# A change to a kernel

A Trainium2 kernel in raw Bass. Each change is traced through the code before it is run; then its result is given, and at the end why.

## The inputs

From the reference program:

~~~python
kernel_name = 'mk_vit_tower_d1_tok_img1024_r4_3bfeac'
~~~

The reference program's inputs, by name, type and shape:

~~~text
x: float32 [16, 4, 128, 256]
L0_tok_w1: float32 [32, 128]
L0_tok_b1: float32 [32]
L0_tok_w2: float32 [512, 32]
L0_tok_b2: float32 [512]
L0_attn_W_qkv: float32 [768, 256]
L0_attn_b_qkv: float32 [768]
L0_attn_W_o: float32 [256, 256]
L0_attn_b_o: float32 [256]
L0_ffn_gate_w: float32 [64, 256]
L0_ffn_gate_bias: float32 [64]
L0_ffn_eg_w: float32 [64, 128, 256]
L0_ffn_eu_w: float32 [64, 128, 256]
L0_ffn_ed_w: float32 [64, 256, 128]
L0_ffn_sg_w: float32 [256, 256]
L0_ffn_su_w: float32 [256, 256]
L0_ffn_sd_w: float32 [256, 256]
~~~

## The kernel

This version passes the check below. Parts that the changes do not touch are left out, as marked.

~~~python
import concourse.bass as bass
from concourse import mybir
from contextlib import ExitStack
F32 = mybir.dt.float32
BF16 = mybir.dt.bfloat16
I32 = mybir.dt.int32
ALU = mybir.AluOpType
ACT = mybir.ActivationFunctionType
AX = mybir.AxisListType.X
SP, PE, POOL = mybir.EngineType.SP, mybir.EngineType.PE, mybir.EngineType.Pool
SCALAR, VECTOR = mybir.EngineType.Activation, mybir.EngineType.DVE
P = 128
NB = 16
NG = 4
D = 256
KT = D // P
TOKENS = NB * P
HID = 32
HEADS, HD = 16, 16
GH = 4
NGRP = HEADS // GH
E, INTER, TOPK = 64, 128, 6
EG, TOPG = 8, 4
EPS = 1e-5
BIG = 3.0e38
NEG = -1.0e30
REGION = TOKENS + P
SLOTS = E * REGION
ROW = D + 2
W_AT, TO_AT = D, D + 1
NTILES = (TOKENS * TOPK - E) // P + E
U = 12
TURNS = -(-NTILES // U)
FULL = TOKENS * TOPK // P // U
NT = TURNS * U
NTAB = NT + 2
RING = 8
NY = 4
NFIN = 6
NROW = 4
TAIL_AHEAD = 2
DEAD = 20
NOWHERE = 1 << 30
WCOLS = KT * 2 * INTER + D
_at = 0
C_AT = {}
for _name, _n in (("ident", P), ("causal", P), ("before", P), ("half", 2), ("ebase", E),
                  ("dest", NB * TOPK), ("spill", 1 + NY), ("upto", E), ("tile", NTAB)):
    C_AT[_name] = (_at, _n)
    _at += _n
C_COLS = _at
def wait(eng, sem, n):
    if not isinstance(n, int) or n > 0:
        eng.wait_ge(sem, n)
def build(nc, x, w1t, b1, w2t, b2, wqkv, bqkv, wo, bo, gate, gbias, sgu, sd, wexp, const, out):
    ds = bass.ds
    slots_dram = nc.dram_tensor("slot_rows", (SLOTS + DEAD * P, ROW), F32, kind="Internal").ap()
    y_dram = nc.dram_tensor("y_rows", (TOKENS * TOPK + NY * P, D), F32, kind="Internal").ap()
    with ExitStack() as ctx:
        def sb(name, shape, dt=F32):
            return ctx.enter_context(nc.sbuf_tensor(name, shape, dt))
        def psum(name):
            return ctx.enter_context(nc.psum_tensor(name, [P, 512], F32))
        def sem(name):
            return ctx.enter_context(nc.semaphore(name))
        const_sb = sb("const_sb", [P, C_COLS])
        def c(name, rows=P):
            at, n = C_AT[name]
            return const_sb[0:rows, at:at + n]
        ident = c("ident")
        ident_b = sb("ident_b", [P, P], BF16)
        causal_b = sb("causal_b", [P, GH, P], BF16)
        before_b = sb("before_b", [P, P], BF16)
        ones_b = sb("ones_b", [P, P], BF16)
        upto_b = sb("upto_b", [E, E], BF16)
        w1_sb = sb("w1_sb", [P, HID])
        b1_sb = sb("b1_sb", [HID, 1])
        w2_sb = sb("w2_sb", [HID, NG, P])
# ... lines 79 to 115 left out
        ont = sb("ont", [P, KT, P])
        row = sb("row", [P, NROW - 2, TOPK, ROW])
        gth = sb("gth", [P, E])
        score = sb("score", [P, E])
        gmx = sb("gmx", [P, EG + TOPG])
        gmx8 = sb("gmx8", [P, 8])
        gmr = sb("gmr", [P, EG + TOPG])
        gsel = sb("gsel", [P, EG])
        masked = sb("masked", [P, 2, E + 2])
        top8 = sb("top8", [P, 8])
        topr = sb("topr", [P, E + 2])
        tsum = sb("tsum", [P, 1])
        tinv = sb("tinv", [P, 2])
        sel_b = sb("sel_b", [P, 2, E], BF16)
        selsum = sb("selsum", [P, E + 1], BF16)
        key0 = sb("key0", [P, E])
        key = sb("key", [P, E])
        key8 = sb("key8", [P, 8])
        wraw = sb("wraw", [P, TOPK])
        wjunk = sb("wjunk", [P, TOPK, E])
        slot_ix = sb("slot_ix", [P, NROW, TOPK], I32)
        cnt_i = sb("cnt_i", [E, 2], I32)
        n_f = sb("n_f", [E, 1])
        n_first = sb("n_first", [1, 1])
        nt_f = sb("nt_f", [E, 4])
        nt_b = sb("nt_b", [E, 1], BF16)
        cum = sb("cum", [E, 1])
        past = sb("past", [E, NTAB])
        tab = sb("tab", [1, 5, NTAB])
        tabf = sb("tabf", [1, NTAB + 1])
        tab_i = sb("tab_i", [1, NTAB, 4], I32)
        rank_i = sb("rank_i", [1, NTAB], I32)
        slot_i = sb("slot_i", [1, NTAB + U], I32)
        live = sb("live", [1, TURNS + 1])
        last_turn = sb("last_turn", [1, 1], I32)
        wring = sb("wring", [P, RING, WCOLS])
        xring = sb("xring", [P, U, ROW])
        y = sb("y", [P, NY, D])
        pads = sb("pads", [P, 1 + NY, ROW])
        early_rows = xring[:].rearrange("p (i k) n -> p i k n", k=TOPK)
        def row_of(img):
            n = img % NROW
            return row[:, n, :, :] if n < NROW - 2 else early_rows[:, n - NROW + 2, :, :]
        spare = wring[:].rearrange("p r n -> p (r n)")
        junk = spare[:, 0:NG * D]
        flat = x_sb[:].rearrange("p b g d -> p (b g d)")
        x2t_all = x_sb[:].rearrange("p b g d -> p (b g) d")
        at = NB * D
        sth = flat[:, at:at + 2 * 2 * D].rearrange("p (m n) -> p m n", m=2)
        at += 2 * 2 * D
        sht = flat[:, at:at + 4 * 2 * D].rearrange("p (t m n) -> p t m n", t=2, m=2)
        at += 4 * 2 * D
        fin_sb = flat[:, at:at + NFIN * TOPK * D].rearrange("p (i k n) -> p i k n", k=TOPK, n=D)
        xt = prob[:, :, 0:KT, :]
        silu, hm, ht = probt[:, :, 0, :], probt[:, :, 1, :], probt[:, :, 2, :]
        ps = [psum(f"ps{i}") for i in range(8)]
        psQ, psO, psA, psX, psC = ps[0:4], ps[4], ps[5], ps[6], ps[7]
        psS, psT = ps[0:2], ps[2:4]
        psG, psU, psD, psL = ps[0:2], ps[2:4], ps[4:6], ps[4:8]
        s = {}
        def S(name):
            if name not in s:
                s[name] = sem(name)
            return s[name]
        weights_in = {name: S(f"{name}_in") for name in ("w1", "b1", "w2", "b2", "wqkv", "bqkv", "wo", "bo", "gbias",
                                                         "gate", "sgu", "sd")}
        const_in = S("const_in")
        x_in = [S(f"x_in{i}") for i in range(7)]
        for name in ("consts_ready", "sum_act", "sum_dve", "tok_chain", "tok_hid", "tok_tanh",
                     "tok_h", "bv_spread", "bv_projected", "bias_joined", "tok_w", "tok_shift", "tok_exp",
                     "mix_chain", "ln1_done", "xn_transposed", "xnt_ready", "qk_done", "q_ready", "k_ready",
                     "qk_bias", "v_done", "v_ready", "scores_done", "nmax_ready", "exp_done",
                     "prob_transposed", "probt_ready", "pv_done", "ot_ready", "ot_turned", "c2_chain", "o_ready",
                     "o_transposed", "ont_ready", "bias_added", "proj_done", "ln_chain", "x2_ready", "var_ready", "root_ready", "var_eps", "half_set",
                     "x2_transposed", "x2t_ready", "gate_done", "gate_tanh", "g_chain", "score_read", "sel_ready",
                     "pos_done", "key_read", "d_chain", "pool_step", "gu_done", "gu_silu", "sh_chain", "counted",
                     "shared_done", "h2_ready", "row_ready", "t_chain", "t_count", "t_cum", "t_past", "t_rows",
                     "tab_ready", "xt_done", "xt_ready",
                     "up_done", "silu_done", "h_ready", "h_turned", "ht_ready", "down_done", "pads_zero", "pads_ready", "y_ready",
                     "fin_half", "fin_pair", "fin_ready"):
            S(name)
        scattered = [S(f"scattered{i}") for i in range(NROW)]
        padded = S("padded")
        w_in = [S(f"w_in{q}") for q in range(U)]
        xt_in = [S(f"xt_in{q}") for q in range(U)]
        y_out = [S(f"y_out{a}") for a in range(NY)]
        stored = S("stored")
        fin_in = [S(f"fin_in{j}") for j in range(NFIN)]
        block = ctx.enter_context(nc.Block())
        def image_loop(eng, step, first, last):
            for b in range(first, last + 1):
                step(b, b % 2)
        PARTS = ((0, 1), (1, 4), (4, 8), (8, 12), (12, NB))
        PART_AT = {0: 2, 3: 3, 7: 4}
        ACT_SUMS = {-3: (0, 1, 2), -1: (4, 5), 0: (8,), 1: (9,), 2: (10, 11), 3: (12,), 4: (13,), 5: (14,), 6: (15,)}
        DVE_SUMS = {-3: (3,), -1: (6, 7)}
        def part_at(part):
            bank, col = ((psA, 0), (psX, 0), (psC, 0), (psC, E), (psC, E))[part]
            n = PARTS[part][1] - PARTS[part][0]
            return bank[0:HID, col:col + n], bank[:, col:col + NG * n]
        TABLES = 4
        MUL_AT = {2: 1, 8: 2, 13: 3}
        def has(b, lo=0, hi=NB - 1):
            return not isinstance(b, int) or lo <= b <= hi
        def tile_loop(eng, engine, step, first, drain):
            for t in range(first, 0):
                step(0, t, t, False)
            for i in range(FULL):
                for q in range(U):
                    step(i, q, U * i + q, False)
            last = eng.value_load(last_turn[0:1, 0:1], min_val=FULL - 1, max_val=TURNS - 1)
            with eng.Fori(FULL, TURNS) as i:
                with eng.If(i < last + 1):
                    for q in range(U):
                        step(i, q, U * i + q, False)
            for q in range(drain):
                step(last + 1, q, U * last + (U + q), True)
            return last
        def loaded(src, engine, most):
            why = "the table's making bounds it for any counts"
            _, vals = nc.values_load_multi_w_load_instructions(src, engines=[engine], min_val=0, max_val=max(most),
                                                               skip_runtime_bounds_check_because=why)
            return [nc.s_assert_within(v, 0, m, skip_runtime_bounds_check_because=why)
                    for v, m in zip(vals, most)]
        @block.sync
        def _(sp):
            def load_image(j):
                sp.dma_start(x_sb[:, j, :, :], x[j].rearrange("g c d -> c g d")).then_inc(x_in[j], 16)
            load_image(0)
            sp.dma_start(w1_sb[:], w1t).then_inc(weights_in["w1"], 16)
            sp.dma_start(b1_sb[:], b1).then_inc(weights_in["b1"], 16)
            sp.dma_start(w2_sb[:], w2t).then_inc(weights_in["w2"], 16)
            sp.dma_start(b2_sb[:], b2).then_inc(weights_in["b2"], 16)
            load_image(1)
            sp.dma_start(const_sb[:], const).then_inc(const_in, 16)
            load_image(2)
            load_image(3)
            sp.dma_start(wqkv_sb[:], wqkv).then_inc(weights_in["wqkv"], 16)
            sp.dma_start(bqkv_sb[:], bqkv).then_inc(weights_in["bqkv"], 16)
            sp.dma_start(wo_sb[:], wo).then_inc(weights_in["wo"], 16)
            sp.dma_start(bo_sb[:], bo.to_broadcast([P, D])).then_inc(weights_in["bo"], 16)
            for j in range(1, 4):
                sp.dma_start(x_sb[:, 4 * j:4 * j + 4, :, :].rearrange("p b g d -> p (b g) d"),
                             x[4 * j:4 * j + 4].rearrange("b g c d -> c (b g) d")).then_inc(x_in[3 + j], 16)
            sp.dma_start(gbias_sb[:], gbias.to_broadcast([P, E])).then_inc(weights_in["gbias"], 16)
            sp.dma_start(gate_sb[:], gate).then_inc(weights_in["gate"], 16)
            sp.dma_start(sgu_sb[:], sgu).then_inc(weights_in["sgu"], 16)
            sp.dma_start(sd_sb[:], sd).then_inc(weights_in["sd"], 16)
            sp.wait_ge(S("pads_ready"), 1)
            sp.dma_start(slots_dram[0:SLOTS, :].rearrange("(e r) n -> r e n", e=E)[0:P],
                         pads[:, 0:1, :].to_broadcast([P, E, ROW])).then_inc(padded, 16)
            for k in range(0, DEAD, NY):
                sp.dma_start(slots_dram[SLOTS + k * P:SLOTS + (k + NY) * P, :].rearrange("(a r) n -> r a n", a=NY),
                             pads[:, 1:1 + NY, :]).then_inc(padded, 16)
            sp.wait_ge(padded, 16 + 16 * (DEAD // NY))
            for n in range(NROW):
                sp.wait_ge(scattered[n], 16 * TOPK * NB // NROW)
            sp.wait_ge(S("tab_ready"), TABLES)
            def load_tile(i, q, t, tail):
                u, uq = t + 1, (q + 1) % U
                at, slot, ex, fresh = loaded(tab_i[0:1, ds(u, 1), :].rearrange("p a b -> p (a b)"), SP,
                                             (SLOTS + (DEAD - 1) * P, RING - 1, E - 1, 1))
                wait(sp, S("down_done"), u - RING + 1)
                sp.dma_start(wring[:, ds(slot, 1), :], wexp[ds(ex, 1)].rearrange("a p d -> p a d"),
                             cond=fresh).then_inc(w_in[uq], 16)
                wait(sp, y_out[uq % NY], 16 * (U // NY * (i + (q + 1) // U - 1) + uq // NY + 1))
                sp.dma_start(xring[:, uq, :], slots_dram[ds(at, P), :]).then_inc(xt_in[uq], 16)
            last = tile_loop(sp, SP, load_tile, -1, 0)
            sp.wait_ge(xt_in[0], 16 * last + 32)
            sp.wait_ge(w_in[0], 16 * last + 32)
            for a in range(NY):
                sp.wait_ge(y_out[a], 16 * (U // NY) * last + 16 * (U // NY))
            for b in range(NB):
                wait(sp, S("fin_ready"), b - NFIN + 1)
                sp.dma_start(fin_sb[:, b % NFIN, :, :].rearrange("p k d -> p (k d)"),
                             y_dram[b * P * TOPK:(b + 1) * P * TOPK, :].rearrange(
                                 "(p k) d -> p (k d)", k=TOPK)).then_inc(fin_in[b % NFIN], 16)
        @block.gpsimd
        def _(pool):
            pool.wait_ge(const_in, 16)
            nc.gpsimd.memset(pads[:], 0.0).then_inc(S("pads_zero"), 1)
            pool.wait_ge(S("pads_zero"), 1)
            nc.gpsimd.tensor_copy(pads[:, :, TO_AT:TO_AT + 1].rearrange("p a o -> p (a o)").bitcast(I32),
                                  c("spill").bitcast(I32)).then_inc(S("pads_ready"), 1)
            def roots(lo, hi, n):
                nc.gpsimd.tensor_scalar(rv[:, lo:hi], mv[:, lo:hi, 1], EPS, None, ALU.add).then_inc(S("var_eps"), 1)
                pool.wait_ge(S("var_eps"), n)
                nc.gpsimd.tensor_tensor(rs[:, lo:hi], rv[:, lo:hi], minus_half[:, lo:hi], ALU.pow).then_inc(
                    S("root_ready"), 1)
            nc.gpsimd.memset(minus_half[:], -0.5).then_inc(S("half_set"), 1)
            pool.wait_ge(S("half_set"), 1)
            for n in range(2):
                pool.wait_ge(S("var_ready"), n + 1)
                roots(n, n + 1, n + 1)
            pool.wait_ge(S("bias_joined"), 1)
            def step(b, par):
                v, e = b + 1, b - 3
                def scatter(choices):
                    for k in choices:
                        nc.gpsimd.indirect_dma_start(
                            out=slots_dram,
                            out_offset=bass.IndirectOffsetOnAxis(ap=slot_ix[:, e % NROW, k:k + 1], axis=0),
                            in_=row_of(e)[:, k, :], in_offset=None).then_inc(scattered[e % NROW], 16)
                if has(v):
                    pool.wait_ge(S("ln1_done"), v + 1)
                    nc.gpsimd.tensor_tensor(h_all[:, v, :], h_all[:, v, :], bo_sb[:], ALU.add).then_inc(
                        S("bias_added"), 1)
                ahead = TAIL_AHEAD if b == NB else 0
                if ahead:
                    pool.wait_ge(S("row_ready"), e + 1)
                    scatter(range(ahead))
                if -2 < b <= NB:
                    pool.wait_ge(S("var_ready"), b + 4 if b < 0 else 2 * b + 4 if b <= 12 else b + 16)
                    roots(0 if has(b + 3) else 1, 2 if has(b - 1) else 1, b + 4)
                if has(e):
                    pool.wait_ge(S("row_ready"), e + 1)
                    pool.sem_inc(S("pool_step"), 1)
                    scatter(range(ahead, TOPK))
            image_loop(pool, step, -2, NB + 2)
            pool.wait_ge(S("tab_ready"), TABLES)
            def scatter_tile(i, q, t, tail):
                a = q % NY
                turn = U // NY * i + q // NY
                pool.wait_ge(S("y_ready"), t + 1)
                wait(pool, y_out[a], 16 * turn)
                pool.sem_inc(S("pool_step"), 1)
                nc.gpsimd.indirect_dma_start(
                    out=y_dram,
                    out_offset=bass.IndirectOffsetOnAxis(ap=xring[:, q, TO_AT:TO_AT + 1].bitcast(I32), axis=0),
                    in_=y[:, a, :], in_offset=None, bounds_check=TOKENS * TOPK + NY * P - 1,
                    oob_is_err=False).then_inc(y_out[a], 16)
            tile_loop(pool, POOL, scatter_tile, 0, 0)
        @block.scalar
        def _(act):
            summed = [0]
            def sum_image(b):
                act.wait_ge(x_in[min(b, 3 + b // 4)], 16)
                if summed[0]:
                    act.wait_ge(S("sum_act"), summed[0])
                summed[0] += 1
                nc.scalar.activation(junk, x_sb[:, b, :, :].rearrange("p g d -> p (g d)"), ACT.Identity,
                                     accum_out=xsum[:, b:b + 1]).then_inc(S("sum_act"), 1)
            def mixing_tanh(part):
                lo, hi = PARTS[part]
                act.wait_ge(S("tok_hid"), 2 * part + 1)
                nc.scalar.activation(gel[:, 3, lo:hi], gel[:, 2, lo:hi], ACT.Tanh, scale=0.7978845608028654).then_inc(
                    S("tok_tanh"), 1)
            def mixing_exp(part):
                lo, hi = PARTS[part]
                act.wait_ge(S("tok_shift"), part + 1)
                nc.scalar.activation(wexpd[:, lo:hi, :], wshift[:, lo:hi, :], ACT.Exp).then_inc(S("tok_exp"), 1)
            sum_image(0)
            mixing_tanh(0)
            sum_image(1)
            mixing_exp(0)
            sum_image(2)
            def shared_silu(j):
                for m in range(2):
                    act.wait_ge(S("gu_done"), 4 * j + m + 1)
                    wait(act, S("sh_chain"), 2 * (j - 1) + m + 1)
                    nc.scalar.activation(sth[:, m, :], psG[m][:], ACT.Silu).then_inc(S("gu_silu"), 1)
            def step(b, par):
                a, v, cc, d, q = b + 2, b + 1, b - 1, b - 2, 1 - par
                if b == 1:
                    mixing_exp(2)
                def exp(img, g):
                    n, sp = NGRP * img + g, g % 2
                    act.wait_ge(S("nmax_ready"), n + 1)
                    wait(act, S("prob_transposed"), n - 1)
                    for j in range(GH):
                        last = nc.scalar.activation(prob[:, sp, j, :], psQ[g][:, j * P:(j + 1) * P], ACT.Exp,
                                                    bias=nmax[:, g, j:j + 1])
                    last.then_inc(S("exp_done"), 1)
                def turn(g):
                    n, sp = NGRP * b + g, g % 2
                    act.wait_ge(S("prob_transposed"), n + 1)
                    wait(act, S("pv_done"), n - 1)
                    nc.scalar.copy(probt[:, sp].rearrange("p a k -> p (a k)"), psQ[g][:]).then_inc(
                        S("probt_ready"), 1)
                def keys(m):
                    for half in range(2):
                        last = nc.scalar.activation(kpair[:, par, m, half, :], psA[:, (2 + m) * P:(3 + m) * P],
                                                    ACT.Identity, bias=bk_half[:, m, half:half + 1],
                                                    scale=c("half")[:, half:half + 1])
                    last.then_inc(S("k_ready"), 1)
                def queries(m):
                    nc.scalar.activation(qt[:, par, m, :], psA[:, m * P:(m + 1) * P], ACT.Identity,
                                         bias=bq_small[:, m:m + 1], scale=HD ** -0.5).then_inc(S("q_ready"), 1)
# ... lines 404 to 414 left out
                for img in ACT_SUMS.get(b, ()):
                    sum_image(img)
                if b > 1 and b - 1 in PART_AT:
                    mixing_exp(PART_AT[b - 1])
                if has(d):
# ... lines 420 to 456 left out
                if b in PART_AT:
                    mixing_tanh(PART_AT[b])
                if isinstance(b, int) and b == NB + 1:
                    shared_silu(0)
            image_loop(act, step, -2, NB + 1)
            act.wait_ge(S("tab_ready"), TABLES)
            nc.scalar.activation(silu[:, 0, :], silu[:, 1, :], ACT.Silu)
            def tile_step(i, q, t, tail):
                u = t + 1
                if not tail:
                    act.wait_ge(S("xt_done"), u + 1)
                    wait(act, S("up_done"), u - 1)
                    nc.scalar.copy(xt[:, (q + 1) % 2].rearrange("p a k -> p (a k)"),
                                   psT[(q + 1) % 2][:, 0:D]).then_inc(S("xt_ready"), 1)
                if has(t, 0, NT) and not tail:
                    act.wait_ge(S("up_done"), t + 1)
                    wait(act, S("h_ready"), t - 1)
                    nc.scalar.activation(silu[:, q % 2, :], psS[q % 2][:, 0:INTER], ACT.Silu).then_inc(
                        S("silu_done"), 1)
                if has(t - 1, 0, NT):
                    act.wait_ge(S("h_turned"), t)
                    wait(act, S("down_done"), t - 2)
                    nc.scalar.copy(ht[:, (q + 1) % 2, :], ps[4 + (q + 1) % 2][:, 0:P]).then_inc(S("ht_ready"), 1)
            tile_loop(act, SCALAR, tile_step, -1, 1)
            for j in range(1, 4):
                shared_silu(j)
# ... lines 483 to 487 left out
        def _(dve):
            tok = [0]
            def link(ins, chain, base, count):
                count[0] += 1
                ins.then_inc(S(chain), 1)
                dve.wait_ge(S(chain), base + count[0])
            def start(chain):
                dve.sem_clear(S(chain))
                return [0]
            nc.vector.memset(ones_b[:], 1.0)
            nc.vector.memset(selsum[:, 0:E], 0.0)
            nc.vector.memset(selsum[:, E:E + 1], float(DEAD - NY))
            nc.vector.memset(gmx[:, EG:], BIG)
            nc.vector.memset(masked[:, :, E:], BIG)
# ... lines 502 to 506 left out
            def sum_image(b):
                dve.wait_ge(x_in[min(b, 3 + b // 4)], 16)
                nc.vector.reduce_sum(xsum[:, b:b + 1], x_sb[:, b, :, :].rearrange("p g d -> p (g d)"),
                                     axis=AX).then_inc(S("sum_dve"), 1)
            def lk(ins):
                link(ins, "tok_chain", 0, tok)
            def hidden(part):
                lo, hi = PARTS[part]
                at = part_at(part)[0]
                dve.wait_ge(weights_in["b1"], 16)
                dve.wait_ge(S("tok_h"), part + 1)
                g = [gel[:, k, lo:hi] for k in range(5)]
                lk(nc.vector.tensor_scalar(g[0], at, 1.0 / D, b1_sb[:, 0:1], ALU.mult, ALU.add))
                lk(nc.vector.tensor_tensor(g[1], g[0], g[0], ALU.mult))
                lk(nc.vector.tensor_scalar(g[1], g[1], 0.044715, 1.0, ALU.mult, ALU.add))
                nc.vector.tensor_tensor(g[2], g[0], g[1], ALU.mult).then_inc(S("tok_hid"), 1)
            def constants():
                dve.wait_ge(const_in, 16)
                nc.vector.tensor_copy(ident_b[:], ident)
                for k in range(GH):
                    nc.vector.tensor_copy(causal_b[:, k, :], c("causal"))
                nc.vector.tensor_copy(before_b[:], c("before"))
                nc.vector.tensor_copy(upto_b[:], c("upto", E)).then_inc(S("consts_ready"), 1)
            def gelu(part):
                lo, hi = PARTS[part]
                g = [gel[:, k, lo:hi] for k in range(5)]
                dve.wait_ge(S("tok_tanh"), part + 1)
                nc.vector.scalar_tensor_tensor(out=g[4], in0=g[3], scalar=1.0, in1=g[0],
                                               op0=ALU.add, op1=ALU.mult).then_inc(S("tok_hid"), 1)
            def shift(part):
# ... lines 537 to 540 left out
                lk(nc.vector.scalar_tensor_tensor(
                    out=wtok[:, lo:hi, :], in0=at.rearrange("p (g b) -> p b g", g=NG), scalar=0.5,
                    in1=b2_sb[:].unsqueeze(1).to_broadcast([P, n, NG]), op0=ALU.mult, op1=ALU.add))
                lk(nc.vector.tensor_reduce(wsm[:, 0, lo:hi], wtok[:, lo:hi, :], axis=AX, op=ALU.max))
                nc.vector.tensor_tensor(wshift[:, lo:hi, :], wtok[:, lo:hi, :],
                                        wsm[:, 0, lo:hi].unsqueeze(2).to_broadcast([P, n, NG]),
                                        ALU.subtract).then_inc(S("tok_shift"), 1)
            def weights(part):
                lo, hi = PARTS[part]
                n = hi - lo
                dve.wait_ge(S("tok_exp"), part + 1)
                lk(nc.vector.tensor_reduce(wsm[:, 1, lo:hi], wexpd[:, lo:hi, :], axis=AX, op=ALU.add))
                lk(nc.vector.reciprocal(wsm[:, 2, lo:hi], wsm[:, 1, lo:hi]))
                lk(nc.vector.tensor_tensor(wtok[:, lo:hi, :], wexpd[:, lo:hi, :],
                                           wsm[:, 2, lo:hi].unsqueeze(2).to_broadcast([P, n, NG]), ALU.mult))
# ... lines 556 to 560 left out
            def image(t, img):
                return t[:, ds(img, 1), :].rearrange("p a d -> p (a d)")
            def mix(a, g):
                hb = image(h_all, a)
                xg = x_sb[:, ds(a, 1), g, :].rearrange("p a d -> p (a d)")
                wg = wtok[:, ds(a, 1), g:g + 1].rearrange("p a d -> p (a d)")
                if g == 0:
                    dve.sem_clear(S("mix_chain"))
                    nc.vector.tensor_scalar(hb, xg, wg, None, ALU.mult).then_inc(S("mix_chain"), 1)
                    return
                dve.wait_ge(S("mix_chain"), g)
                nc.vector.scalar_tensor_tensor(out=hb, in0=xg, scalar=wg, in1=hb, op0=ALU.mult,
                                               op1=ALU.add).then_inc(S("mix_chain"), 1)
            def apply(src, dst, which):
                return nc.vector.tensor_scalar(dst, src, mv[:, which, 0:1], rs[:, which:which + 1],
                                               ALU.subtract, ALU.mult)
            def nmax_of(b, g):
                dve.wait_ge(S("scores_done"), NGRP * b + g + 1)
                nc.vector.tensor_reduce(nmax[:, g, :], psQ[g][:].rearrange("p (a k) -> p a k", a=GH), axis=AX,
                                        op=ALU.max, negate=True).then_inc(S("nmax_ready"), 1)
            o3 = psX[:].rearrange("p (h d) -> p h d", d=2 * HD)
            def den_of(cc):
                dve.wait_ge(S("ot_turned"), cc + 1)
                nc.vector.reciprocal(rden[:], o3[:, :, HD:HD + 1].rearrange("p h o -> p (h o)")).then_inc(
                    S("c2_chain"), 1)
            def normalise(cc):
                dve.wait_ge(S("c2_chain"), cc + 1)
                wait(dve, S("o_transposed"), cc)
                nc.vector.tensor_tensor(o_sb[:].rearrange("p (h d) -> p h d", d=HD), o3[:, :, 0:HD],
                                        rden[:].unsqueeze(2).to_broadcast([P, HEADS, HD]), ALU.mult).then_inc(
                    S("o_ready"), 1)
            ROUTE = 12
            def route(d, q, k):
# ... lines 594 to 599 left out
                if k == 1:
                    dve.wait_ge(S("score_read"), d + 1)
                else:
                    dve.wait_ge(S("g_chain"), k - 1)
                mk = masked[:, q, :]
                def done(ins):
                    ins.then_inc(S("g_chain"), 1)
                if k == 1:
                    done(nc.vector.tensor_reduce(gmx[:, 0:EG], score[:].rearrange("p (g e) -> p g e", g=EG),
                                                 axis=AX, op=ALU.max))
                elif k == 2:
                    done(nc.vector.max(gmx8[:], gmx[:]))
# ... lines 612 to 623 left out
                elif k == 8:
                    nc.vector.tensor_scalar(sel_b[:, q, :], topr[:, 0:E], -BIG, None, ALU.is_equal).then_inc(
                        S("sel_ready"), 1)
                    done(nc.vector.reduce_sum(tsum[:], top8[:, 2:8], axis=AX))
                elif k == 9:
                    done(nc.vector.tensor_scalar(tsum[:], tsum[:], 1e-8, None, ALU.add))
                elif k == 10:
                    done(nc.vector.reciprocal(tinv[:, q:q + 1], tsum[:]))
                elif k == 11:
                    at = C_AT["dest"][0]
                    done(nc.vector.tensor_copy(
                        row_of(d)[:, :, TO_AT:TO_AT + 1].rearrange("p k o -> p (k o)").bitcast(I32),
                        const_sb[:, ds(at + TOPK * d, TOPK)].bitcast(I32)))
                elif k == ROUTE:
                    pass
            def place(d, q, k):
# ... lines 640 to 651 left out
                elif k == 3:
                    dve.wait_ge(S("d_chain"), 2)
                    nc.vector.tensor_scalar(slot_ix[:, d % NROW, :], key8[:, 0:TOPK], 1.0, None, ALU.subtract)
                elif k == 4:
                    nc.vector.tensor_tensor(wjunk[:], key[:].unsqueeze(1).to_broadcast([P, TOPK, E]),
                                            key8[:, 0:TOPK].unsqueeze(2).to_broadcast([P, TOPK, E]),
                                            ALU.is_equal).then_inc(S("d_chain"), 1)
                elif k == 5:
                    dve.wait_ge(S("d_chain"), 3)
                    nc.vector.tensor_tensor(wjunk[:], wjunk[:], masked[:, q, 0:E].unsqueeze(1).to_broadcast([P, TOPK, E]),
                                            ALU.mult).then_inc(S("d_chain"), 1)
                elif k == 6:
                    dve.wait_ge(S("d_chain"), 4)
                    nc.vector.reduce_sum(wraw[:], wjunk[:], axis=AX).then_inc(S("d_chain"), 1)
                elif k == 7:
                    dve.wait_ge(S("d_chain"), 5)
                    nc.vector.tensor_scalar(row_of(d)[:, :, W_AT:W_AT + 1].rearrange("p k o -> p (k o)"), wraw[:],
                                            tinv[:, q:q + 1], None, ALU.mult).then_inc(S("row_ready"), 1)
            def shared_mul(j):
                for m in range(2):
                    dve.wait_ge(S("gu_silu"), 2 * j + m + 1)
                    dve.wait_ge(S("gu_done"), 4 * j + 3 + m)
                    wait(dve, S("shared_done"), 4 * (j - 1))
                    nc.vector.tensor_tensor(sht[:, j % 2, m, :], sth[:, m, :], psU[m][:], ALU.mult).then_inc(
                        S("sh_chain"), 1)
            def shared_out(j):
                for n in range(4):
                    hb = h_all[:, 4 * j + n, :]
                    dve.wait_ge(S("shared_done"), 4 * j + n + 1)
                    nc.vector.tensor_tensor(hb, hb, psD[n % 2][:, 0:D], ALU.add).then_inc(S("h2_ready"), 1)
            def step(b, par):
# ... lines 683 to 717 left out
                if b == 0:
                    hidden(2)
                lo, hi = 0 if has(a) else 1, 2 if has(cc) else 1
                ln = [0]
                def norm_step(ins):
                    ins.then_inc(S("ln_chain"), 1)
                    ln[0] += 1
# ... lines 725 to 761 left out
                if has(cc):
                    dve.wait_ge(S("root_ready"), b + 4)
                    wait(dve, scattered[cc % NROW], 16 * TOPK * (cc // NROW))
                    apply(image(h_all, cc).unsqueeze(1).to_broadcast([P, TOPK, D]), row_of(cc)[:, :, 0:D], 1).then_inc(S("x2_ready"), 1)
                if b in PART_AT:
                    gelu(PART_AT[b])
                if b > 1 and b - 1 in PART_AT:
                    weights(PART_AT[b - 1])
            def first_norm(n):
                mix(n, 0)
                for g in range(1, NG):
                    mix(n, g)
                dve.wait_ge(S("mix_chain"), NG)
                nc.vector.bn_stats(st[:, n, :], image(h_all, n)).then_inc(S("ln_chain"), 1)
                dve.wait_ge(S("ln_chain"), n + 1)
                nc.vector.bn_aggr(mv[:, n, :], st[:, n, :]).then_inc(S("var_ready"), 1)
            def first_apply(n):
                dve.wait_ge(S("root_ready"), n + 1)
                apply(image(h_all, n), xn[:, n, :], n).then_inc(S("ln1_done"), 1)
# ... lines 781 to 801 left out
            def lt(ins):
                link(ins, "t_chain", 0, tn)
# ... lines 804 to 811 left out
            nc.vector.tensor_copy(nt_b[:], nt_f[:, 1:2]).then_inc(S("t_rows"), 1)
            dve.wait_ge(S("t_cum"), 1)
            lt(nc.vector.tensor_copy(cum[:], psX[0:E, 0:1]))
            nc.vector.tensor_scalar(past[:], c("tile", E), cum[:, 0:1], None, ALU.is_ge).then_inc(S("t_rows"), 1)
            dve.wait_ge(S("t_past"), 1)
            ex, before, rank = (psX[0:1, k * NTAB:(k + 1) * NTAB] for k in range(3))
            lt(nc.vector.tensor_tensor(tab[:, 1, :], c("tile", 1), before, ALU.subtract))
            lt(nc.vector.tensor_scalar(tab[:, 1, :], tab[:, 1, :], float(P), None, ALU.mult))
            lt(nc.vector.scalar_tensor_tensor(out=tab[:, 4, :], in0=psC[0:1, 0:NTAB], scalar=n_first[:, 0:1],
                                              in1=tab[:, 1, :], op0=ALU.add, op1=ALU.subtract))
            lt(nc.vector.scalar_tensor_tensor(out=tab[:, 2, :], in0=ex, scalar=float(REGION), in1=tab[:, 4, :],
                                              op0=ALU.mult, op1=ALU.add))
            lt(nc.vector.tensor_scalar(tab[:, 3, :], tab[:, 2, :], float(SLOTS + (DEAD - 1) * P), None, ALU.min))
            nc.vector.tensor_copy(tab_i[:, :, 0], tab[:, 3, :]).then_inc(S("tab_ready"), 1)
            nc.vector.tensor_scalar(tab_i[:, :, 2], ex, float(E - 1), None, ALU.min).then_inc(S("tab_ready"), 1)
            lt(nc.vector.tensor_copy(rank_i[:], rank))
            lt(nc.vector.tensor_copy(tabf[:, 1:NTAB + 1], rank))
            nc.vector.tensor_single_scalar(tab_i[:, :, 1], rank_i[:], RING - 1, ALU.bitwise_and)
            lt(nc.vector.tensor_single_scalar(slot_i[:, 2:NTAB + 2], rank_i[:], RING - 1, ALU.bitwise_and))
            nc.vector.tensor_tensor(tab_i[:, :, 3], tabf[:, 1:NTAB + 1], tabf[:, 0:NTAB],
                                    ALU.not_equal).then_inc(S("tab_ready"), 1)
            lt(nc.vector.tensor_scalar(live[:], psX[0:1, 0:NTAB:U][:, 0:TURNS + 1], float(E), None, ALU.is_lt))
            lt(nc.vector.reduce_sum(live[:, 0:1], live[:, 0:TURNS], axis=AX))
            nc.vector.tensor_scalar(last_turn[:], live[:, 0:1], -1.0, None, ALU.add).then_inc(S("tab_ready"), 1)
            dve.wait_ge(S("tab_ready"), TABLES)
            shared_mul(0)
            shared_out(0)
            def tile_step(i, q, t, tail):
                if not tail:
                    dve.wait_ge(xt_in[q], 16 * i + 16)
                    dve.wait_ge(S("silu_done"), t + 1)
                    wait(dve, S("h_turned"), t - 1)
                    nc.vector.tensor_tensor(hm[:, q % 2, :], silu[:, q % 2, :], psS[q % 2][:, INTER:2 * INTER],
                                            ALU.mult).then_inc(S("h_ready"), 1)
                v, a = t - 2, (q - 2) % NY
                if has(v, 0, NT):
                    dve.wait_ge(S("down_done"), t - 1)
                    turn = U // NY * i + (q - 2) // NY
                    wait(dve, y_out[a], 16 * turn)
                    nc.vector.tensor_scalar(y[:, a, :], ps[6 + q % 2][:, 0:D],
                                            xring[:, (q - 2) % U, W_AT:W_AT + 1], None,
                                            ALU.mult).then_inc(S("y_ready"), 1)
            tile_loop(dve, VECTOR, tile_step, 0, 2)
            for b in range(NB + 2):
                if b in MUL_AT:
                    shared_mul(MUL_AT[b])
                if b < NB:
                    f = fin_sb[:, b % NFIN, :, :]
                    dve.wait_ge(fin_in[b % NFIN], 16 * (b // NFIN) + 16)
                    nc.vector.tensor_tensor(f[:, 0:3, :], f[:, 0:3, :], f[:, 3:6, :], ALU.add).then_inc(
                        S("fin_half"), 1)
                if b >= 2:
                    f = fin_sb[:, (b - 2) % NFIN, :, :]
                    dve.wait_ge(S("fin_pair"), 2 * (b - 2) + 2)
                    nc.vector.tensor_tensor(h_all[:, b - 2, :], f[:, 0, :], f[:, 2, :], ALU.add).then_inc(
                        S("fin_ready"), 1)
                if 1 <= b <= NB:
                    f = fin_sb[:, (b - 1) % NFIN, :, :]
                    dve.wait_ge(S("fin_half"), b)
                    nc.vector.tensor_tensor(f[:, 0, :], f[:, 0, :], f[:, 1, :], ALU.add).then_inc(S("fin_pair"), 1)
                    if b - 1 < 4:
                        dve.wait_ge(S("h2_ready"), b)
                        rest = h_all[:, b - 1, :]
                    else:
                        dve.wait_ge(S("shared_done"), b)
                        rest = psL[(b - 1) % 4][:, 0:D]
                    nc.vector.tensor_tensor(f[:, 2, :], f[:, 2, :], rest, ALU.add).then_inc(S("fin_pair"), 1)
        @block.tensor
        def _(pe):
            def mm(*a, **k):
                return nc.tensor.matmul(*a, **k)
            def both(dst, lhs, rhs):
                for k in range(KT):
                    last = mm(dst, lhs(k), rhs(k), start=k == 0, stop=k == KT - 1)
                return last
            def mixing_in(part):
                lo, hi = PARTS[part]
                at = part_at(part)[0]
                pe.wait_ge(weights_in["w1"], 16)
                for name, sums in (("sum_act", ACT_SUMS), ("sum_dve", DVE_SUMS)):
                    pe.wait_ge(S(name), sum(img < hi for part_of in sums.values() for img in part_of))
                mm(at, w1_sb[:], xsum[:, lo:hi], start=True, stop=True).then_inc(S("tok_h"), 1)
            def mixing_out(part):
                lo, hi = PARTS[part]
                n, at = hi - lo, part_at(part)[1]
                pe.wait_ge(weights_in["w2"], 16)
                pe.wait_ge(S("tok_hid"), 2 * part + 2)
                for g in range(NG):
                    last = mm(at[:, g * n:(g + 1) * n], w2_sb[:, g, :], gel[:, 4, lo:hi], start=True, stop=True)
                last.then_inc(S("tok_w"), 1)
# ... lines 902 to 905 left out
            def shared_up(j, m):
                pe.wait_ge(S("x2t_ready"), 4 * j + 4)
                x4 = x2t_all[:, 4 * j:4 * j + 4, :]
                both((psG + psU)[m][:], lambda k: sgu_sb[:, k, m * P:(m + 1) * P],
                     lambda k: x4[:, :, k * P:(k + 1) * P]).then_inc(S("gu_done"), 1)
            def shared_down(j):
                pe.wait_ge(S("sh_chain"), 2 * j + 2)
                for n in range(4):
                    wait(pe, S("h2_ready"), 4 * j + n - 1)
                    both(psD[n % 2][:, 0:D], lambda k: sht[:, j % 2, k, n * P:(n + 1) * P],
                         lambda k: sd_sb[:, k, :]).then_inc(S("shared_done"), 1)
            FIRST_CHUNK = {(NB, 2): 0, (NB, 3): 1, (NB + 1, 2): 2, (NB + 2, 1): 3}
            def shared_between(b, k):
                part = FIRST_CHUNK.get((b, k)) if isinstance(b, int) else None
                if part is not None:
                    shared_up(0, part)
            def step(b, par):
# ... lines 923 to 944 left out
                def turn(g):
                    n, sp = NGRP * b + g, g % 2
                    pe.wait_ge(S("exp_done"), n + 1)
                    for j in range(GH):
                        last = nc.tensor.transpose(psQ[g][:, j * P:(j + 1) * P], prob[:, sp, j, :], ident)
                    last.then_inc(S("prob_transposed"), 1)
                def pv(g):
                    n, sp = NGRP * b + g, g % 2
                    pe.wait_ge(S("probt_ready"), n + 1)
                    if g == 0:
                        pe.wait_ge(S("v_ready"), b + 1)
                        wait(pe, S("ot_ready"), b)
                    for j in range(GH):
                        last = mm(psO[32 * j:32 * j + 32, g * P:(g + 1) * P], vaug[:, par, 2 * g + j % 2 + 8 * (j // 2), :],
                                  probt[:, sp, j, :], start=True, stop=True)
                    last.then_inc(S("pv_done"), 1)
                def two(dst, src, done):
                    for k in range(KT):
                        last = nc.tensor.transpose(dst[:, k * P:(k + 1) * P], src[:, k * P:(k + 1) * P], ident)
                    last.then_inc(S(done), 1)
                def project():
                    for m in (2, 3, 0, 1):
                        last = both(psA[:, m * P:(m + 1) * P], lambda k: wqkv_sb[:, k, m * P:(m + 1) * P],
                                    lambda k: xnt[:, par, k, :])
                    last.then_inc(S("qk_done"), 1)
# ... lines 970 to 1000 left out
                if has(cc):
                    pe.wait_ge(S("o_ready"), cc + 1)
                    wait(pe, S("key_read"), e + 1)
                    if has(e) and b in PART_AT:
                        pe.wait_ge(S("tok_hid"), 2 * PART_AT[b] + 1)
                    if has(e) and b - 1 in PART_AT:
                        pe.wait_ge(S("tok_shift"), PART_AT[b - 1] + 1)
                    two(psC, o_sb, "o_transposed")
# ... lines 1009 to 1042 left out
                if b == -2:
                    pe.wait_ge(S("bv_spread"), 1)
                    pe.wait_ge(weights_in["wo"], 16)
                    both(psC[:, 0:D], lambda k: bv_wide[:, k, :], lambda k: wo_sb[:, k, :]).then_inc(
                        S("bv_projected"), 1)
                if b == 0:
                    mixing_out(2)
            image_loop(pe, step, -2, NB + 2)
            pe.wait_ge(S("counted"), NB)
            pe.wait_ge(S("key_read"), NB)
            mm(psX[0:E, 0:1], selsum[:, 0:E], ones_b[:, 0:1], start=True, stop=True)
            mm(psX[0:E, 1:2], selsum[:, 1:E + 1], ones_b[:, 0:1], start=True, stop=True)
            mm(psX[0:1, E:2 * E], ones_b[:, 0:1], selsum[:, 0:E], start=True, stop=True).then_inc(S("t_count"), 1)
            pe.wait_ge(S("t_rows"), 1)
            mm(psX[0:E, 0:1], upto_b[:], nt_b[:], start=True, stop=True).then_inc(S("t_cum"), 1)
            pe.wait_ge(S("t_rows"), 2)
            for k in range(3):
                mm(psX[0:1, k * NTAB:(k + 1) * NTAB], nt_f[:, k:k + 1], past[:], start=True, stop=True)
            mm(psC[0:1, 0:NTAB], nt_f[:, 3:4], past[:], start=True, stop=True).then_inc(S("t_past"), 1)
            shared_down(0)
            pe.wait_ge(S("tab_ready"), TABLES)
            pe.wait_ge(S("h2_ready"), 4)
            slots = {}
            def tile_step(i, q, t, tail):
                u = t + 1
                if not tail:
                    uq = (q + 1) % U
                    pe.wait_ge(xt_in[uq], 16 * (i + (q + 1) // U) + 16)
                    wait(pe, S("xt_ready"), u - 1)
                    for k in range(KT):
                        last = nc.tensor.transpose(psT[uq % 2][:, k * P:(k + 1) * P],
                                                   xring[:, uq, k * P:(k + 1) * P], ident)
                    last.then_inc(S("xt_done"), 1)
                def slot_of(first, n):
                    row_at = slot_i[0:1, ds(first + 2, n)]
                    return loaded(row_at, PE, (RING - 1,) * n)
                if q <= 0:
                    slots.clear()
                    if q == 0:
                        slots.update(zip((-2, -1, 0), slot_of(t - 2, 3)))
                if has(t, 0, NT) and not tail:
                    pe.wait_ge(S("xt_ready"), t + 1)
                    pe.wait_ge(w_in[q], 16 * i + 16)
                    wait(pe, S("h_ready"), t - 1)
                    both(psS[q % 2][:, 0:2 * INTER], lambda k: xt[:, q % 2, k, :],
                         lambda k: wring[:, ds(slots[q], 1), k * 2 * INTER:(k + 1) * 2 * INTER]).then_inc(
                        S("up_done"), 1)
                    if q + 1 < U:
                        slots[q + 1], = slot_of(t + 1, 1)
                v = t - 1
                if has(v, 0, NT) and not (tail and q):
                    vq = (q - 1) % 2
                    pe.wait_ge(S("h_ready"), v + 1)
                    wait(pe, S("ht_ready"), v - 1)
                    nc.tensor.transpose(ps[4 + vq][:, 0:P], hm[:, vq, :], ident).then_inc(S("h_turned"), 1)
                v = t - 2
                if has(v, 0, NT):
                    vq = q % 2
                    pe.wait_ge(S("ht_ready"), v + 1)
                    wait(pe, S("y_ready"), v - 1)
                    mm(ps[6 + vq][:, 0:D], ht[:, vq, :], wring[:, ds(slots[q - 2], 1), KT * 2 * INTER:WCOLS],
                       start=True, stop=True).then_inc(S("down_done"), 1)
            last = tile_loop(pe, PE, tile_step, -1, 2)
            pe.wait_ge(S("y_ready"), U * last + U)
            pe.wait_ge(S("xt_ready"), U * last + (U + 1))
            def late_up(j, m):
                if j > 1:
                    if m < 2:
                        pe.wait_ge(S("gu_silu"), 2 * (j - 1) + m + 1)
                    else:
                        pe.wait_ge(S("sh_chain"), 2 * (j - 1) + m - 1)
                both((psG + psU)[m][:], lambda k: sgu_sb[:, k, m * P:(m + 1) * P],
                     lambda k: x2t_all[:, 4 * j:4 * j + 4, k * P:(k + 1) * P]).then_inc(S("gu_done"), 1)
            def late_down(j):
                pe.wait_ge(S("sh_chain"), 2 * j + 2)
                for n in range(4):
                    b = 4 * j + n
                    if b >= 8:
                        pe.wait_ge(S("fin_pair"), 2 * (b - 4) + 2)
                    mm(psL[b % 4][:, 0:D], ident, h_all[:, b, :], start=True, stop=False)
                    for k in range(KT):
                        last = mm(psL[b % 4][:, 0:D], sht[:, j % 2, k, n * P:(n + 1) * P], sd_sb[:, k, :],
                                  start=False, stop=k == KT - 1)
                    last.then_inc(S("shared_done"), 1)
# ... lines 1127 to 1136 left out
_ARGS = ("x", "w1t", "b1", "w2t", "b2", "wqkv", "bqkv", "wo", "bo", "gate", "gbias", "sgu", "sd", "wexp",
         "const")
def kernel(x, L0_tok_w1, L0_tok_b1, L0_tok_w2, L0_tok_b2, L0_attn_W_qkv, L0_attn_b_qkv, L0_attn_W_o, L0_attn_b_o,
# ... lines 1140 to 1144 left out
    def rows(w):
        w = np.asarray(w)
        return np.ascontiguousarray(w.T.reshape(KT, P, w.shape[0]).transpose(1, 0, 2))
    const = np.zeros((P, C_COLS), np.float32)
    def put(name, v):
        at, n = C_AT[name]
        const[:, at:at + n] = v
# ... lines 1152 to 1156 left out
    put("ebase", np.arange(E)[None, :] * REGION + P + 1)
    at = (np.arange(NB)[None, :, None] * P + p[:, None, None]) * TOPK + np.arange(TOPK)
    spill = np.full((P, 1 + NY), NOWHERE, np.int32)
    spill[:, 1:] = TOKENS * TOPK + np.arange(NY)[None, :] * P + p[:, None]
    put("spill", spill.view(np.float32))
    put("dest", at.astype(np.int32).reshape(P, NB * TOPK).view(np.float32))
    put("upto", p[:, None] <= np.arange(E)[None, :])
    put("tile", np.arange(NTAB)[None, :])
# ... lines 1165 to 1182 left out
    aps = [nc.dram_tensor(n, arrays[n].shape, mybir.dt.from_np(arrays[n].dtype), kind="ExternalInput").ap()
           for n in _ARGS]
    out = nc.dram_tensor("out", (TOKENS, D), F32, kind="ExternalOutput").ap()
# ... lines 1186 to 1189 left out
~~~

## The check

Each version is built for the chip and then run in the instruction-level simulator with its race detector on. The run must end, and the outputs must be finite and agree with the reference within bounds. A version can fail by a data race, a semaphore race, a deadlock, NaN or inf, wrong values, a read of memory that it has not written, or a refusal by the build. The simulator fills memory that was never written with NaN and refuses most reads of bytes that still belong to an earlier tile.

## Change 1, to the kernel above

~~~diff
--- before.py
+++ after.py
@@ -29,17 +29,17 @@
 ROW = D + 2
 W_AT, TO_AT = D, D + 1
 NTILES = (TOKENS * TOPK - E) // P + E
-U = 12
+U = 6
 TURNS = -(-NTILES // U)
 FULL = TOKENS * TOPK // P // U
 NT = TURNS * U
 NTAB = NT + 2
 RING = 8
-NY = 4
+NY = 6
 NFIN = 6
 NROW = 4
 TAIL_AHEAD = 2
-DEAD = 20
+DEAD = 12
 NOWHERE = 1 << 30
 WCOLS = KT * 2 * INTER + D
 _at = 0
@@ -149,7 +149,8 @@
         live = sb("live", [1, TURNS + 1])
         last_turn = sb("last_turn", [1, 1], I32)
         wring = sb("wring", [P, RING, WCOLS])
-        xring = sb("xring", [P, U, ROW])
+        xring = sb("xring", [P, 2 * TOPK, ROW])
+        place_of = sb("place_of", [P, U, 2], I32)
         y = sb("y", [P, NY, D])
         pads = sb("pads", [P, 1 + NY, ROW])
         early_rows = xring[:].rearrange("p (i k) n -> p i k n", k=TOPK)
@@ -190,7 +191,7 @@
                      "x2_transposed", "x2t_ready", "gate_done", "gate_tanh", "g_chain", "score_read", "sel_ready",
                      "pos_done", "key_read", "d_chain", "pool_step", "gu_done", "gu_silu", "sh_chain", "counted",
                      "shared_done", "h2_ready", "row_ready", "t_chain", "t_count", "t_cum", "t_past", "t_rows",
-                     "tab_ready", "xt_done", "xt_ready",
+                     "tab_ready", "row_read", "xt_done", "xt_ready",
                      "up_done", "silu_done", "h_ready", "h_turned", "ht_ready", "down_done", "pads_zero", "pads_ready", "y_ready",
                      "fin_half", "fin_pair", "fin_ready"):
             S(name)
@@ -275,14 +276,11 @@
                 u, uq = t + 1, (q + 1) % U
                 at, slot, ex, fresh = loaded(tab_i[0:1, ds(u, 1), :].rearrange("p a b -> p (a b)"), SP,
                                              (SLOTS + (DEAD - 1) * P, RING - 1, E - 1, 1))
-                wait(sp, S("down_done"), u - RING + 1)
+                wait(sp, S("row_read"), u - U + 1)
                 sp.dma_start(wring[:, ds(slot, 1), :], wexp[ds(ex, 1)].rearrange("a p d -> p a d"),
                              cond=fresh).then_inc(w_in[uq], 16)
-                wait(sp, y_out[uq % NY], 16 * (U // NY * (i + (q + 1) // U - 1) + uq // NY + 1))
                 sp.dma_start(xring[:, uq, :], slots_dram[ds(at, P), :]).then_inc(xt_in[uq], 16)
             last = tile_loop(sp, SP, load_tile, -1, 0)
-            sp.wait_ge(xt_in[0], 16 * last + 32)
-            sp.wait_ge(w_in[0], 16 * last + 32)
             for a in range(NY):
                 sp.wait_ge(y_out[a], 16 * (U // NY) * last + 16 * (U // NY))
             for b in range(NB):
@@ -341,10 +339,12 @@
                 pool.sem_inc(S("pool_step"), 1)
                 nc.gpsimd.indirect_dma_start(
                     out=y_dram,
-                    out_offset=bass.IndirectOffsetOnAxis(ap=xring[:, q, TO_AT:TO_AT + 1].bitcast(I32), axis=0),
+                    out_offset=bass.IndirectOffsetOnAxis(ap=place_of[:, q, 1:2], axis=0),
                     in_=y[:, a, :], in_offset=None, bounds_check=TOKENS * TOPK + NY * P - 1,
                     oob_is_err=False).then_inc(y_out[a], 16)
-            tile_loop(pool, POOL, scatter_tile, 0, 0)
+            last = tile_loop(pool, POOL, scatter_tile, 0, 0)
+            pool.wait_ge(xt_in[0], 16 * last + 32)
+            pool.wait_ge(w_in[0], 16 * last + 32)
         @block.scalar
         def _(act):
             summed = [0]
@@ -845,12 +845,17 @@
                                             ALU.mult).then_inc(S("h_ready"), 1)
                 v, a = t - 2, (q - 2) % NY
                 if has(v, 0, NT):
+                    dve.wait_ge(S("row_read"), t - 1)
                     dve.wait_ge(S("down_done"), t - 1)
                     turn = U // NY * i + (q - 2) // NY
                     wait(dve, y_out[a], 16 * turn)
                     nc.vector.tensor_scalar(y[:, a, :], ps[6 + q % 2][:, 0:D],
-                                            xring[:, (q - 2) % U, W_AT:W_AT + 1], None,
+                                            place_of[:, (q - 2) % U, 0:1].bitcast(F32), None,
                                             ALU.mult).then_inc(S("y_ready"), 1)
+                if not tail:
+                    wait(dve, y_out[q % NY], 16 * (U // NY * i + q // NY))
+                    nc.vector.tensor_copy(place_of[:, q, :], xring[:, q, W_AT:TO_AT + 1].bitcast(I32)).then_inc(
+                        S("row_read"), 1)
             tile_loop(dve, VECTOR, tile_step, 0, 2)
             for b in range(NB + 2):
                 if b in MUL_AT:
@@ -1076,10 +1081,10 @@
                 def slot_of(first, n):
                     row_at = slot_i[0:1, ds(first + 2, n)]
                     return loaded(row_at, PE, (RING - 1,) * n)
-                if q <= 0:
+                if q == 0:
+                    known = {k - U: slots[k] for k in (U - 2, U - 1, U) if k in slots}
                     slots.clear()
-                    if q == 0:
-                        slots.update(zip((-2, -1, 0), slot_of(t - 2, 3)))
+                    slots.update(known if len(known) == 3 else zip((-2, -1, 0), slot_of(t - 2, 3)))
                 if has(t, 0, NT) and not tail:
                     pe.wait_ge(S("xt_ready"), t + 1)
                     pe.wait_ge(w_in[q], 16 * i + 16)
@@ -1087,7 +1092,7 @@
                     both(psS[q % 2][:, 0:2 * INTER], lambda k: xt[:, q % 2, k, :],
                          lambda k: wring[:, ds(slots[q], 1), k * 2 * INTER:(k + 1) * 2 * INTER]).then_inc(
                         S("up_done"), 1)
-                    if q + 1 < U:
+                    if q + 1 < U or isinstance(i, int) and i + 1 < FULL:
                         slots[q + 1], = slot_of(t + 1, 1)
                 v = t - 1
                 if has(v, 0, NT) and not (tail and q):
~~~

### Trace

1. The hunks in order.
 - Constants: `U` 12→6, `NY` 4→6, `DEAD` 20→12. From these, FULL = 96/6 = 16, NTILES = 95+64 = 159, TURNS = 27, NT = 162, NTAB = 164.
 - SBUF: `xring` stays 12 rows as `2 * TOPK`; new `place_of` [P,6,2] I32.
 - Semaphores: new `row_read`; `w_in` and `xt_in` shrink to 6, `y_out` grows to 6.
 - SP: the load waits on `row_read` instead of `down_done` and `y_out`; the two final waits leave.
 - Pool: scatter offsets come from `place_of[:, q, 1:2]`; the two final waits arrive.
 - DVE: a `row_read` wait, the weight taken from `place_of`, and a copy xring→place_of.
 - PE: slot values carried across unrolled turns.

2. Table shapes. `psX[0:1, k*NTAB:...]` for three k ends at 492 of 512 fp32 columns, one bank. `0:NTAB:U` gives 28 entries, and `[:, 0:TURNS + 1]` takes 28. The largest tab_i index is u = 6*26+6 = 162, below 164. slot_i has 170 columns, written through 165; the tail's `ds(t, 3)` at t = 162 ends at 164. All fit.

3. Dead tiles. pads go out in blocks of 6: k = 0 and 6, two DMAs, and the wait `16 + 16 * (DEAD // NY)` = 48 matches three DMAs. `selsum[:, E]` is 6.0, exact in bf16, summing to 768 over 128 partitions. The printed formula subtracts tile*P, so dead tiles walk down from SLOTS+6P. The last turn starts with a live tile, so it has at most 5 dead, plus one look-ahead: the lowest start is SLOTS+P. The part of the count at omitted lines 804 to 811 is not seen. Do two scatters in flight share a spill target? Block d carries spill d mod 6, and at most five successive dead tiles are scattered, so targets differ. The bound `TOKENS * TOPK + NY * P - 1` and y_dram's rows grow together.

4. wring overwrite. Load u may replace rank r-8, whose last tile is at most u-8. The former guard was `down_done` ≥ u-7. Now `wait(sp, S("row_read"), u - U + 1)` needs u-5 copies, the last from DVE step t = u-6. That step passed `dve.wait_ge(S("down_done"), t - 1)` = u-7 before issuing the copy, since the copy is written after it. Example u = 20: row_read ≥ 15, copy of tile 14, down_done ≥ 13, tiles 0..12 finished; 20-8 = 12. First trips: u = 8 gives row_read ≥ 3, copy of tile 2, down_done ≥ 1, tile 0. Exactly enough.

5. xring overwrite. Load u replaces tile u-6 in the same row. The DVE reader of that row is the copy itself, counted by row_read. The PE transposes precede `xt_done` → `xt_ready` → `up_done` → `silu_done`, and DVE's step u-6 waits `silu_done` ≥ t+1. The scatter no longer reads xring, so the dropped y_out wait guarded nothing remaining. `early_rows` keeps its 12 rows, and SP waits every `scattered[n]` before the first load.

6. Do reused w_in and xt_in values race? The next increment of index q is issued after row_read of tile t. Before that, PE passed `w_in[q]` at 16*i+16 and xt_in (both precede up_done), and DVE passed `xt_in[q]`. Each count is consumed before the next DMA starts, as the Trainium skill's DMA page asks of one semaphore per in-flight slot.

7. place_of. Its writer is DVE's copy at step t; readers are the multiply at step t+2 and the Pool scatter. Read after write on DVE: the multiply waits `row_read` ≥ t-1, covering tile t-2. This is needed, because the Trainium skill's Vector page says the DRAIN does not make a same-engine read-after-write safe. Pool waits `y_ready` ≥ t+1, whose multiply followed that wait. Overwrite: the copy waits `y_out[q % NY]` ≥ 16*i, the completion of the tile t-6 scatter, which also implies that tile's multiply is done. At i = 0 the count is 0 and skipped; at i = 1, q = 0 it is 16, tile 0's scatter. Closed.

8. Is the I32 copy legal and exact? Both sides are 4-byte SBUF data. The Vector page says integers are converted to fp32, exact only below 2^24, yet also recommends an INT32 copy as moving the same bytes. Under the worse reading, destinations (below 2^14) and NOWHERE = 2^30 stay exact, and a weight's bits lose only low mantissa bits, near 2^-18 relative. Neither reading changes the result materially.

9. y buffers. a = (q-2)%6, turn = i + (q-2)//6. At q = 0: a = 4, wait 16*(i-1), the earlier scatters of buffer 4. At q = 2: a = 0, wait 16*i. Tail q = 1: a = 5, turn = last. SP's final `16*last + 16` on six semaphores covers each scatter before y_dram is read.

10. Cycle? Load u needs DVE step u-6, which needs PE step u-6, which transposes tile u-5; load u-5 needs only row_read u-10. DVE's y_out wait at step t concerns scatter t-6, whose y_ready came at step t-4. Progress holds. The tail needs row_read ≤ U*last+U, which equals the increments made.

11. PE slots. t = -1 leaves the empty dict. At i = 0, q = 0, known is empty and `slot_of(-2, 3)` loads. At q = 5 with i+1 < 16, slots[6] is loaded; the next turn maps 4,5,6 to -2,-1,0. Turn 15 loads no slots[6], so the register loop finds two known and reloads; the loop body and the tail do likewise. No value crosses the `If`.

12. Moved final waits: xt_in[0] and w_in[0] receive last+2 increments, so 16*last+32 is met on Pool. SP's later fin loads go to x_sb, not xring or wring.

13. Space: pads +2064 and y +2048 bytes dominate; `place_of` is 48 and the tables shrink. Net growth is under 4 KiB; the total needs omitted allocations and cannot be formed.

14. Nothing traced breaks. The riskiest access is SP's reload of wring under `row_read`, closed by DVE's `down_done` wait standing before the copy. The remaining doubt is the unseen space total and unseen table lines. The forecast is a pass.

Verdict before the run: it passes the check (chance of passing: 84 in 100).

### Result

The version passed the check.

## Why change 1 passed

A near version failed with a data race:

~~~text
RaceCondition: Single-core race (core 0)
READ(place_of) without proper synchronization with prior op WRITE(place_of) which is DVE instruction #1075, but this READ is only synchronized with DVE instructions through #1074.
Prior Instruction I-9105 : DVE TensorCopy wait:S[y_out5]>=R[DVE_tmp_9028] out=[dt.int32@place_of_set+10:[[12, 128], [1, 2]]] in=[dt.int32@xring_set+1546:[[3096, 128], [1, 2]]]  update:S[row_read]++1
[cut]
~~~

From that version to this one:

~~~diff
--- before.py
+++ after.py
@@ -846,4 +846,5 @@
                 v, a = t - 2, (q - 2) % NY
                 if has(v, 0, NT):
+                    dve.wait_ge(S("row_read"), t - 1)
                     dve.wait_ge(S("down_done"), t - 1)
                     turn = U // NY * i + (q - 2) // NY
~~~

The place that could most easily have broken is `place_of`. DVE's `tensor_copy` writes it at step t, and DVE's own multiply reads it at step t+2 as the weight. `dve.wait_ge(S("row_read"), t - 1)` counts the copies through tile t-2, so it orders that pair.

The near version differs by that line alone. Its message names the prior write, copy #1075 at `place_of_set+10` (q = 5), and a read synchronized only through #1074. The reader is not named, but the added line and the count fit the multiply two steps later, in the second tail step; the copy's wait value is a register, so it stands in the register loop. In earlier steps PE waits `h_ready` ≥ t to transpose `hm` before the matmul behind `down_done` ≥ t-1, and that reaches DVE's step t-1, past the copy. In the second tail step `not (tail and q)` skips that transpose. There `down_done` reaches back through `y_ready` only to the multiply issued just before the copy, and the copy increments only `row_read`.

The rule, from the message, is that DVE's issue order is not taken as synchronization. The Trainium skill's Vector page agrees that a same-engine read-after-write is not safe by DRAIN, but reports that one intervening DVE op removes the staleness. Here one op intervenes, the multiply of the first tail step, so harm from the near version on a chip is not shown (not run).

The other overwrites hold too: place_of by `y_out` ≥ 16*i, xring by `row_read` with the `silu_done` wait before the copy, and wring by `row_read` with the `down_done` wait before it.

The trace in hindsight. Step 7 decided it: it named the copy-to-multiply pair, the `row_read` ≥ t-1 wait and the Vector page's rule, which is exactly what the near version lacks. Step 14 ranked the wring reload as riskiest; the near run shows the fault at `place_of`, which step 7 had already closed. Step 3's walk of dead tiles rests partly on left-out lines, and step 13's total on left-out allocations. The pass settles the space doubt and, for the checked input, the table doubt. It does not settle which reading of the I32 copy in step 8 the chip follows.

To carry over. When a DVE value is moved into a new staging buffer that a later DVE instruction reads, check that an explicit drain or a wait that covers the copy, such as one on the copy's own semaphore, stands before the reader; a count reached through other engines may stop at the instruction just before the copy.
